# A change to a kernel

A Trainium2 kernel in raw Bass. Each change is traced through the code before it is run; then its result is given, and at the end why.

## The inputs

The reference program's inputs, by name, type and shape:

~~~text
x: float32 [4, 256, 256]
fside_BxS2xS2_0: float32 [4, 256, 256]
ctx_1024: float32 [4, 256, 128]
L0_attn_w_kv_a: float32 [256, 320]
L0_attn_q_a_gamma: float32 [192]
L0_attn_w_qb: float32 [192, 3072]
L0_attn_kv_a_gamma: float32 [64]
L0_attn_w_kvb: float32 [64, 4096]
L0_attn_w_o: float32 [2048, 256]
L0_ffn_router_w: float32 [32, 256]
L0_ffn_e_bias: float32 [32]
L0_ffn_W_gate: float32 [32, 256, 128]
L0_ffn_W_up: float32 [32, 256, 128]
L0_ffn_W_down: float32 [32, 128, 256]
L0_ffn_shared_gate: float32 [256, 256]
L0_ffn_shared_up: float32 [256, 256]
L0_ffn_shared_down: float32 [256, 256]
~~~

## The kernel

This version passes the check below. Parts that the changes do not touch are left out, as marked.

~~~python
from contextlib import ExitStack
import concourse.bass as bass
from concourse import mybir
ALU = mybir.AluOpType
ACT = mybir.ActivationFunctionType
AX = mybir.AxisListType
F32 = mybir.dt.float32
BF16 = mybir.dt.bfloat16
U32 = mybir.dt.uint32
P = 128
B, S, D = 4, 256, 256
NT = B * S // P
NJ = S // P
KD = D // P
NH, DN, DR, DV, QL, KL = 16, 128, 64, 128, 192, 64
DQK = KL + DR
HC = 4
GH = 4
NHU = B * NH
E, TOPK, NG, TKG = 32, 4, 8, 3
EG = E // NG
CAP = 40
SLOTS = E * CAP
NS = SLOTS // P
XG = 4
NG_E = E // XG
XR = 64
NPAIR = E // 2
W_TOK, W_WT, W_EX = D, D + 1, D + 1 + TOPK
XW = D + 1 + 2 * TOPK
NZ = 10
MIXED = (5, 6, 7)
FINISH = ("combine", 0), ("mix", 5), ("combine", 1), ("mix", 6), ("combine", 2), ("combine", 3), ("mix", 7), (
    "combine", 4)
I = 128
WE = 2 * KD * I + D
SM_SCALE = 1.0 / float(DN + DR) ** 0.5
EPS_LN, EPS_RMS, EPS_Q, QMAX = 1e-5, 1e-6, 1e-6, 127.0
ROUND = 12582912.0
NOSLOT = 4096.0
BANK_S, BANK_PT, BANK_O, BANK_Q, BANK_W = 0, 2, 3, 4, 5
NBANK = 8
PT_DVE = 0
C_ID, C_MASK, C_TRI, C_COS, C_SIN, C_I32, C_I8, C_SLOT0 = 0, 128, 256, 384, 512, 640, 672, 680
C_TOKEN = 712
NCONST = C_TOKEN + NT
C_EXPERT, C_MIXED = NCONST, NCONST + NPAIR
NLATE = NPAIR + len(MIXED) * P
SLOTS_A, SLOTS_B, SLOTS_C = 9, 10, 5
NHOME = SLOTS_A + SLOTS_B + SLOTS_C
CROSS_AND_ROUTE = (
# ... lines 52 to 56 left out
EVEN_SLOT = ("scores", 0, "norm", 1, "q", "probsT", 2, "qT", 3)
ODD_SLOT = ("norm", "scores", "rope", 0, "probsT", 1, "pv", 2, 3)
Y_AT, WX_AT, WX_FIRST = 19, 55, 11
PREP_AT = (5, 12)
FRONT_AT, FRONT_GAPS, FRONT_NEXT = (6, 36, 50), (0, 2, 5, 8), 4
FILL = (
# ... lines 63 to 71 left out
SCATTER_AFTER = ("x_qscale", "x_round", "x_qT", "x_mm", "x_smooth2", "x_scale2", "x_back2", "x_qscale2")
# ... lines 73 to 81 left out
    for p, at in zip((6, 7), PREP_AT):
# ... lines 83 to 85 left out
    for b, at in zip((1, 2, 3), FRONT_AT):
# ... lines 87 to 95 left out
    def late(kind, b):
        return ("scatter", b, int(kind[7:])) if kind.startswith("scatter") else (kind, b)
# ... lines 98 to 101 left out
        at = 4 * NH * (b + 1) + Y_AT
# ... lines 103 to 172 left out
ITEMS = {
# ... lines 174 to 186 left out
        self.at = {}
# ... lines 188 to 190 left out
        for step in steps:
# ... lines 192 to 205 left out
def decoder_layer(nc, x, fside, ctx_w, w_kv_a, q_gamma, w_qb, kv_gamma, w_kvb, w_o, router_w, e_bias,
# ... lines 207 to 209 left out
    xp_dram = nc.dram_tensor("expert_rows", (SLOTS, XW), F32, kind="Internal").ap()
    y_dram = nc.dram_tensor("expert_out", (E * XR, D), F32, kind="Internal").ap()
    with ExitStack() as stack:
        def sb(name, shape, dt=F32):
            return stack.enter_context(nc.sbuf_tensor(name, shape, dt))
        def sem(name):
            return stack.enter_context(nc.semaphore(name))
        psum = stack.enter_context(nc.psum_tensor("psum", [P, NBANK, 512], F32))
# ... lines 218 to 223 left out
        ones_bf = sb("ones_bf16", [P, P], BF16)
        xres = sb("x_residual", [P, NT, D])
        neg_half = sb("neg_half", [P, 1])
        pos_half = sb("pos_half", [P, 1])
        gam_q = sb("gamma_q", [P, QL])
        gam_kv = sb("gamma_kv", [P, KL])
        bias_e = sb("e_bias", [P, E])
        w_mo = sb("w_folded_out", [P, NH // 2, D])
        fs = sb("fside", [P, B, 2, D])
        cx = sb("ctx", [P, B, 2, I])
        rwT = sb("router_wT", [P, KD, E])
        shT = sb("shared_wT", [P, 3, KD, D])
        reg_a = sb("region_a", [P, 6912])
        reg_b = sb("region_b", [P, 8192])
        reg_c = sb("region_c", [P, 4096])
        reg_g = sb("region_g", [P, 4096])
        reg_h = sb("region_h", [P, 4096])
        wq0 = reg_a[:, 0:NH * DN].rearrange("p (h m) -> p h m", h=NH)
        wkq = reg_a[:, 2048:6144].rearrange("p (h m) -> p h m", h=NH)
        wo = reg_b[:, 0:4096].rearrange("p (h d) -> p h d", h=NH)
        qT = reg_b[:, 4096:6144].rearrange("p (c h t) -> p c h t", c=2, h=HC)
        wf0 = reg_c[:, 0:2048].rearrange("p (h m) -> p h m", h=NH)
        wf1 = reg_c[0:64, 2048:4096].rearrange("p (h m) -> p h m", h=NH)
        oT = reg_g[:, :].rearrange("p (b i t) -> p b i t", b=2, i=NH // 2)
        xpT = reg_g[:, 0:KD * (SLOTS + XR - CAP)].rearrange("p (k s) -> p k s", k=KD)
        kv = reg_h[:, 0:1024].rearrange("p (t m) -> p t m", t=NT)
        kT = reg_h[:, 1024:2048].rearrange("p (b m) -> p b m", b=B)
        qn0 = reg_h[:, 2048:3072].rearrange("p (t m) -> p t m", t=NT)
        qn1 = reg_h[0:64, 3072:4096].rearrange("p (t m) -> p t m", t=NT)
        rows = reg_h[:, 0:NS * D].rearrange("p (i d) -> p i d", i=NS)
        def ybuf(g):
            o = (NS * D + g * 2 * D) % (NG_E * 2 * D)
            return reg_h[:, o:o + 2 * D]
        def home(e):
            s = e % NHOME
            if s < SLOTS_A:
                r, o = reg_a, s * WE
            elif s < SLOTS_A + SLOTS_B:
                r, o = reg_b, (s - SLOTS_A) * WE
            else:
                r, o = reg_c, (s - SLOTS_A - SLOTS_B) * WE
            return r[:, o:o + WE]
        def gate_up_of(e):
            return home(e)[:, 0:2 * KD * I].rearrange("p (k m) -> p k m", k=KD)
        def down_of(e):
            return home(e)[:, 2 * KD * I:WE]
# ... lines 270 to 283 left out
        sq = reg_r[:, 1408:1664]
        qn = reg_r[:, 1664:1664 + 2 * QL].rearrange("p (i m) -> p i m", i=2)
        qa = reg_r[:, 0:1024].rearrange("p (i d) -> p i d", i=4)
        gu = reg_r[:, 1024:2048].rearrange("p (i d) -> p i d", i=4)
# ... lines 288 to 311 left out
        rden = sb("rden", [P, B, 3])
        sm = sb("smooth", [P, B, 36])
        qb = sb("q_bf16", [P, 4, D], BF16)
        qTs = sb("qT_bf16", [P, 4, D], BF16)
# ... lines 316 to 325 left out
        ohp = reg_rt[:, 2 * NJ * E:2 * NJ * E + 256]
        chosen = sb("chosen", [P, NT, E], BF16)
        slotf = sb("slot_f32", [P, 4, NJ * TOPK])
        scat = sb("slot_scatter", [P, NT, TOPK], U32)
        gath = sb("slot_gather", [P, NT, TOPK], U32)
        wtok = sb("token_weights", [P, NT, TOPK])
        h3T_flat = h3T[:].rearrange("p b k t -> p (b k t)")
        shw = h3T_flat[:, 0:1536].rearrange("p (i o d) -> p i o d", i=3, o=2)
        gbuf = reg_b[:, 0:2048].rearrange("p (n d) -> p n d", n=8)
        ld = {k: sem("ld_" + k) for k in ("consts", "x0", "x1", "x2", "x3", "wkva", "gam", "fs", "cx", "rw", "sh", "bias", "late", "meta")}
        ld_fold = [sem(f"ld_fold{i}") for i in range(2)]
        ld_rope_cols = [sem(f"ld_rope_cols{i}") for i in range(2)]
        ld_experts = [sem(f"ld_experts{g}") for g in range(E // XG)]
        ld_rows = [sem(f"ld_rows{i}") for i in range(NS // 2)]
        bank_filled = [sem(f"bank_filled{k}") for k in range(NBANK)]
        bank_emptied = [sem(f"bank_emptied{k}") for k in range(NBANK)]
        names = """consts_ready halves_ready zeros_ready padding_ready meta_zeroed onehot_ready
            ln_stats ln_rstd h_ready squares_ready rms_ready lat_ready
            scores_ready max_ready exp_done probs_normed probsT_done probsT_copied heads_done heads_copied
            rope_parts rope_added ratio_ready smooth_root smooth_ready scaledT_w inv_ready q_ready gate_tanh
            ratio2_ready smooth_root2 smooth_ready2 scaledT_a scaledT_c inv2_ready q2_ready
            chosen_ready weights_ready slots_ready gather_ready shared_tanh xp_zeroed expert_tanh combined out_stored
            dve_chain pool_chain""".split()
        sg = {n: sem(n) for n in names}
        scattered = [sem(f"scattered{b}") for b in range(B)]
        y_stored = [sem(f"y_stored{g}") for g in range(NG_E)]
        gathered = [sem(f"gathered{i}") for i in range(8)]
        block = stack.enter_context(nc.Block())
        def c_(o, n):
            return cst[:, o:o + n]
        ident = c_(C_ID, P)
        def bank(item):
            return psum[:, ring.at[item][0], :]
        def wait_empty(eng, item):
            k, before, _, _ = ring.at[item]
            if before:
                eng.wait_ge(bank_emptied[k], before)
        def wait_filled(eng, item):
            k, _, filled, _ = ring.at[item]
            eng.wait_ge(bank_filled[k], filled)
        def wait_emptied(eng, item):
            k, _, _, after = ring.at[item]
            eng.wait_ge(bank_emptied[k], after)
        def fills(ins, item):
            ins.then_inc(bank_filled[ring.at[item][0]], 1)
        def empties(ins, item):
            ins.then_inc(bank_emptied[ring.at[item][0]], 1)
        step_no = {}
        for step in steps:
            kind = "ln" if step[0] in ("ln1_stats", "x_stats", "r_stats") else step[0]
            step_no[step] = sum(1 for k in step_no.values() if k[0] == kind), kind
            step_no[step] = (kind, step_no[step][0])
        def nth(*step):
            return step_no[step][1]
        q_order = [step for step in steps if step[0] == "qT"]
        @block.sync
        def _(sp):
            def load_expert(e):
                s = ld_experts[e // XG]
                w = gate_up_of(e)
                sp.dma_start(w[:, :, 0:I], w_gate[e].rearrange("(k p) i -> p k i", p=P)).then_inc(s, 16)
                sp.dma_start(w[:, :, I:], w_up[e].rearrange("(k p) i -> p k i", p=P)).then_inc(s, 16)
                sp.dma_start(down_of(e), w_down[e]).then_inc(s, 16)
# ... lines 389 to 392 left out
            sp.dma_start(gam_q[:], q_gamma.partition_broadcast(P)).then_inc(ld["gam"], 16)
            sp.dma_start(gam_kv[:], kv_gamma.partition_broadcast(P)).then_inc(ld["gam"], 16)
            wqh = w_qb.rearrange("p (h m) -> p h m", h=NH)
            kvh = w_kvb.rearrange("p (h m) -> p h m", h=NH)
            woh = w_o.rearrange("(h p) d -> p h d", p=P)
            for i in range(2):
                hs = slice(i * NH // 2, (i + 1) * NH // 2)
                sp.dma_start(wkq[0:KL, hs], kvh[:, hs]).then_inc(ld_fold[i], 16)
                sp.dma_start(wq0[:, hs], wqh[0:P, hs, 0:DN]).then_inc(ld_fold[i], 16)
                sp.dma_start(wkq[KL:P, hs, 0:DN], wqh[P:QL, hs, 0:DN]).then_inc(ld_fold[i], 16)
                sp.dma_start(wo[:, hs], woh[:, hs]).then_inc(ld_fold[i], 16)
                sp.dma_start(wf0[:, hs, KL:], wqh[0:P, hs, DN:]).then_inc(ld_rope_cols[i], 16)
                sp.dma_start(wf1[:, hs, KL:], wqh[P:QL, hs, DN:]).then_inc(ld_rope_cols[i], 16)
            sp.dma_start(xres[:, 2:4, :], xt[1]).then_inc(ld["x1"], 16)
            sp.dma_start(xres[:, 4:6, :], xt[2]).then_inc(ld["x2"], 16)
            sp.dma_start(xres[:, 6:8, :], xt[3]).then_inc(ld["x3"], 16)
            sp.dma_start(fs[:], fside.rearrange("b (o p) d -> p b o d", p=P)).then_inc(ld["fs"], 16)
            sp.dma_start(cx[:], ctx_w.rearrange("b (o p) i -> p b o i", p=P)).then_inc(ld["cx"], 16)
            sp.dma_start(rw[0:E, :], router_w).then_inc(ld["rw"], 16)
            sp.dma_start(bias_e[:], e_bias.partition_broadcast(P)).then_inc(ld["bias"], 16)
            for i, w in enumerate((sh_gate, sh_up, sh_down)):
                sp.dma_start(shw[:, i], w.rearrange("(o p) d -> p o d", p=P)).then_inc(ld["sh"], 16)
            sp.wait_ge(sg["zeros_ready"], 1)
            xz = xp_dram.rearrange("(p a) d -> p (a d)", p=P)
            n = SLOTS * XW // P // NZ
            for i in range(NZ):
                sp.dma_start(xz[:, n * i:n * (i + 1)], zeros[:, 0:n]).then_inc(sg["xp_zeroed"], 16)
            for p in range(NH // 2):
                wait_emptied(sp, ("prepM", p))
            for e in range(SLOTS_A + 5):
                load_expert(e)
            wait_filled(sp, ("fused", NT - 1))
            for e in range(SLOTS_A + 8, SLOTS_A + SLOTS_B):
                load_expert(e)
# ... lines 427 to 432 left out
            wait_emptied(sp, ("h2", B - 1))
            sp.wait_ge(sg["meta_zeroed"], 1)
            sp.dma_start(late, consts[:, NCONST:NCONST + NLATE]).then_inc(ld["late"], 16)
            for b in range(B):
# ... lines 437 to 445 left out
            def store_outputs(i):
                wait_emptied(sp, ("dn", i))
                sp.dma_start(yv[:, 2 * i:2 * i + 2, :], ybuf(i).rearrange("p (i d) -> p i d", i=2)
                             ).then_inc(y_stored[i], 16)
# ... lines 450 to 458 left out
            for i, (_, t) in enumerate(FINISH):
                sp.wait_ge(sg["combined"], i + 1)
                sp.dma_start(ov[:, t, :], xres[:, t, :]).then_inc(sg["out_stored"], 16)
            sp.wait_ge(sg["out_stored"], 16 * NT)
        @block.tensor
        def _(pe):
            def mm(out_, lhsT, rhs, first=True, last=True):
                return nc.tensor.matmul(out_, lhsT, rhs, start=first, stop=last)
            def mm_halves(out_, lhsT, rhs, first=True, last=True):
                h = P // 2
                mm(out_[0:h], lhsT[:, 0:h], rhs, first, last)
                return mm(out_[h:P], lhsT[:, h:P], rhs, first, last)
            def turn(out_, in_, idn=None):
                return nc.tensor.transpose(out_, in_, ident if idn is None else idn)
            def bf(item):
                return bank(item).bitcast(BF16)
            for step in steps:
# ... lines 476 to 478 left out
                elif kind == "hT":
                    t, = a
                    pe.wait_ge(sg["h_ready"], nth("ln1_stats", t // NJ) + 1)
                    wait_empty(pe, step)
                    for k in range(KD):
# ... lines 484 to 495 left out
                elif kind == "latT":
# ... lines 497 to 500 left out
                    turn(bank(step)[:, P:2 * P], kv[:, t, :])
                    fills(turn(bank(step)[0:64, 2 * P:3 * P], qn[:, t % 2, P:QL]), step)
                elif kind == "prepT":
                    h, = a
                    if h % (NH // 2) == 0:
                        pe.wait_ge(ld_fold[h // (NH // 2)], 16 * 4)
                    wait_empty(pe, step)
                    turn(bank(step)[:, 0:P], wq0[:, h, :])
                    turn(bank(step)[:, P:2 * P], wkq[:, h, 0:DN])
                    fills(turn(bank(step)[:, 256:320], wkq[0:KL, h, DN:], ident[0:KL, 0:KL]), step)
                elif kind == "prepM":
                    p, = a
# ... lines 513 to 515 left out
                    for i in range(2):
                        w = wT[:, (2 * p + i) % 4, :]
                        wkT = w[:, P:P + KL]
                        mm_halves(bank(step)[:, i * KL:(i + 1) * KL], w[:, 0:P], wkT)
                        mm(bank(step)[0:64, 128 + i * KL:128 + (i + 1) * KL], w[:, P + KL:2 * P], wkT)
                    for i in range(2):
                        last = mm(bank(step)[i * KL:(i + 1) * KL, 256:512], wT[:, (2 * p + i) % 4, 256:320], wo[:, 2 * p + i, :])
                    fills(last, step)
                elif kind == "q":
                    t, c = a
                    if t < NJ:
                        for p in range(HC * c // 2, HC * (c + 1) // 2):
                            wait_emptied(pe, ("prepM", p))
                        pe.wait_ge(ld_rope_cols[HC * c // (NH // 2)], 32)
                    wait_emptied(pe, ("latT", t))
                    wait_empty(pe, step)
                    mm(bank(step), qn0[:, t, :], wf0[:, HC * c:HC * (c + 1), :], True, False)
                    fills(mm(bank(step), qn1[:, t, :], wf1[:, HC * c:HC * (c + 1), :], False, True), step)
                elif kind == "qT":
                    u = nth(*step)
                    pe.wait_ge(sg["rope_added"], u + 1)
                    wait_empty(pe, step)
                    for i in range(HC):
                        last = turn(bank(step)[:, i * P:(i + 1) * P], qs[:, u % 2, i * P:(i + 1) * P])
                    fills(last, step)
                elif kind == "attention":
                    for k in range(BANK_Q):
                        pe.wait_ge(bank_emptied[k], ring.before_attention[k])
                    pe.wait_ge(sg["consts_ready"], 1)
                elif kind == "scores":
                    hn, = a
                    b, n = hn // NH, hn % NH
                    if n == 0:
                        for j in range(NJ):
                            wait_emptied(pe, ("latT", NJ * b + j))
                    if n % HC == 0:
                        for j in range(NJ):
                            wait_emptied(pe, ("qT", NJ * b + j, n // HC))
                    if hn >= 2:
                        pe.wait_ge(sg["exp_done"], hn - 1)
                    o = psum[:, BANK_S + hn % 2, :]
                    q = qT[:, (hn // HC) % 2, n % HC, :]
                    mm(o[:, 0:P], id_bf[:], mask_bf[:], True, False)
                    mm(o[0:64, 0:64], q[:, 0:64], kT[:, b, 0:64], False, True)
                    mm(o[64:P, 0:P], q[:, 64:P], kT[:, b, 0:P], False, True)
                    mm(o[:, P:3 * P], q[:, P:2 * P], kT[:, b, :], True, False)
                    mm(o[:, 2 * P:3 * P], id_bf[:], mask_bf[:], False, True).then_inc(sg["scores_ready"], 1)
                elif kind == "probsT":
                    hn, = a
                    pe.wait_ge(sg["probs_normed"], hn + 1)
                    if hn >= 1:
                        pe.wait_ge(sg["probsT_copied"], hn)
                    for i in range(3):
                        last = turn(ps_pt[:, i * P:(i + 1) * P], probs[:, hn % 4, i * P:(i + 1) * P])
                    last.then_inc(sg["probsT_done"], 1)
                elif kind == "pv":
                    pr, = a
                    b = pr // (NH // 2)
                    pe.wait_ge(sg["probsT_copied"], 2 * pr + 2)
                    if pr % 2 == 0 and pr:
                        pe.wait_ge(sg["heads_copied"], pr // 2)
                    c0 = (pr % 2) * S
                    for i in range(2):
                        mm(ps_o[i * KL:(i + 1) * KL, c0:c0 + S], kv[:, 2 * b, 0:KL],
                           probsT[:, (2 * pr + i) % 4, 0:2 * P], True, False)
                    for i in range(2):
                        last = mm(ps_o[i * KL:(i + 1) * KL, c0 + P:c0 + S], kv[:, 2 * b + 1, 0:KL],
                                  probsT[:, (2 * pr + i) % 4, 2 * P:3 * P], False, True)
                    last.then_inc(sg["heads_done"], 1)
                elif kind == "tail":
# ... lines 586 to 588 left out
                elif kind in ("y_first", "y_last"):
                    t, = a
                    item = ("y", t)
                    n = NH // 2 - 2
                    quads = (NH // GH) * (t // NJ) + (NH // GH - 1 if kind == "y_first" else NH // GH)
                    pe.wait_ge(sg["heads_copied"], quads)
# ... lines 595 to 634 left out
                elif kind == "x_T":
                    b, = a
                    item = ("xT", b)
                    pe.wait_ge(sg["h_ready"], nth("x_stats", b) + 1)
                    wait_empty(pe, item)
                    for k in range(KD):
# ... lines 641 to 657 left out
                elif kind == "x_qT":
                    b, = a
                    item = ("xqT", b)
                    pe.wait_ge(sg["q_ready"], b + 1)
                    wait_empty(pe, item)
                    for i in range(4):
                        for k in range(KD):
                            o = (i // 2) * 512 + k * 256 + (i % 2) * P
                            last = turn(bf(item)[:, o:o + P], qb[:, i, k * P:(k + 1) * P], id_bf[:])
                    fills(last, item)
                    item = ("xb", b)
                    wait_empty(pe, item)
                    for j in range(NJ):
                        last = mm_halves(bank(item)[:, j * P:(j + 1) * P],
                                         sm[:, b, 10 + j:11 + j].broadcast_to([P, P]), ident)
                    fills(last, item)
                elif kind == "x_mm":
                    b, = a
                    item = ("h1", b)
                    wait_emptied(pe, ("xqT", b))
                    wait_empty(pe, item)
                    f = qTs[:].rearrange("p a d -> p (a d)")
                    for oh_ in range(2):
                        for k in range(KD):
                            w0 = 512 + k * 256 + oh_ * P
                            last = mm(bank(item)[:, oh_ * 256:(oh_ + 1) * 256], f[:, w0:w0 + P],
                                      f[:, k * 256:(k + 1) * 256], k == 0, k == KD - 1)
                    fills(last, item)
# ... lines 686 to 695 left out
                elif kind == "x_qT2":
                    b, = a
                    item = ("aqT", b)
                    pe.wait_ge(sg["q2_ready"], b + 1)
                    wait_empty(pe, item)
                    f = qb[:].rearrange("p a d -> p (a d)")
                    for i in range(4):
                        last = turn(bf(item)[:, i * P:(i + 1) * P], f[:, i * P:(i + 1) * P], id_bf[:])
                    fills(last, item)
                    item = ("wb", b)
                    wait_empty(pe, item)
                    for o in range(2):
                        last = mm_halves(bank(item)[:, o * P:(o + 1) * P],
                                         sm[:, b, 25 + o:26 + o].broadcast_to([P, P]), ident)
                    fills(last, item)
                elif kind == "x_mm2":
                    b, = a
                    item = ("h2", b)
                    wait_emptied(pe, ("aqT", b))
                    wait_empty(pe, item)
                    f = qTs[:].rearrange("p a d -> p (a d)")
                    for j in range(NJ):
                        last = mm(bank(item)[:, j * 256:(j + 1) * 256], f[:, j * P:(j + 1) * P], f[:, 256:512])
                    fills(last, item)
                elif kind == "r_T":
                    b, = a
                    item = ("h3T", b)
                    pe.wait_ge(sg["h_ready"], nth("r_stats", b) + 1)
                    wait_empty(pe, item)
                    for k in range(KD):
# ... lines 726 to 729 left out
                elif kind == "r_logit":
# ... lines 731 to 735 left out
                    for j in range(NJ):
                        for k in range(KD):
                            last = mm_halves(bank(item)[:, j * E:(j + 1) * E], h3T[:, b, k, j * P:(j + 1) * P],
                                      rwT[:, k, :], k == 0, k == KD - 1)
                    fills(last, item)
# ... lines 741 to 784 left out
                elif kind == "gate_up":
# ... lines 786 to 790 left out
                    if g == 0:
                        pe.wait_ge(sg["padding_ready"], 1)
                    wait_empty(pe, item)
                    for pair in range(XG // 2):
# ... lines 795 to 801 left out
                elif kind == "mix":
                    t, = a
                    pe.wait_ge(sg["onehot_ready"], NPAIR)
                    wait_emptied(pe, ("dn", NG_E - 1))
                    wait_empty(pe, step)
# ... lines 807 to 818 left out
                elif kind == "down":
# ... lines 820 to 823 left out
                    for pair in range(XG // 2):
                        for side in range(2):
                            e = g * XG + 2 * pair + side
                            c0 = pair * P + side * XR
                            last = mm(bank(item)[side * XR:(side + 1) * XR, pair * 256:(pair + 1) * 256],
                                      hET[:, g % 2, c0:c0 + XR], down_of(e))
                    fills(last, item)
        @block.scalar
        def _(act):
            def copy(out_, in_, scale=1.0):
                return nc.scalar.activation(out_, in_, ACT.Copy, scale=scale)
            for step in steps:
                kind, a = step[0], step[1:]
                if kind == "hT":
                    t, = a
                    wait_filled(act, step)
                    if t >= 2:
                        wait_filled(act, ("fused", t - 2))
                    empties(copy(hT_f[:, t % 2, :], bank(step)[:, 0:256]), step)
                elif kind == "fused":
                    t, = a
                    wait_filled(act, step)
                    if t >= 1:
                        act.wait_ge(sg["squares_ready"], t)
                        act.wait_ge(sg["lat_ready"], t)
                    nc.scalar.activation(sq[:, 0:QL], bank(step)[:, 0:QL], ACT.Square, scale=float(QL) ** -0.5,
                                         accum_out=ssq[:, t, 0:1])
                    nc.scalar.activation(sq[:, QL:QL + KL], bank(step)[:, QL:QL + KL], ACT.Square,
                                         scale=float(KL) ** -0.5, accum_out=ssq[:, t, 1:2]
                                         ).then_inc(sg["squares_ready"], 1)
                    empties(copy(fused_s, bank(step)[:, 0:QL + KL + DR]), step)
                elif kind == "latT":
                    t, = a
                    wait_filled(act, step)
                    copy(qn0[:, t, :], bank(step)[:, 0:P])
                    copy(kT[:, t // 2, (t % 2) * P:(t % 2 + 1) * P], bank(step)[:, P:2 * P])
                    empties(copy(qn1[:, t, :], bank(step)[0:64, 2 * P:3 * P]), step)
                elif kind == "prepT" and a[0] % 2 == 0:
                    h, = a
                    wait_filled(act, step)
                    if h >= 4:
                        wait_filled(act, ("prepM", h // 2 - 2))
                    empties(copy(wT[:, h % 4, :], bank(step)[:, 0:320]), step)
                elif kind == "q":
                    t, c = a
                    u = nth(*step)
                    wait_filled(act, step)
                    if u >= 2:
                        wait_filled(act, q_order[u - 2])
                    if u >= 2:
                        act.wait_ge(sg["rope_added"], u - 1)
                    empties(copy(qs[:, u % 2], bank(step), SM_SCALE), step)
                elif kind == "qT":
                    t, c = a
                    b = t // NJ
                    wait_filled(act, step)
                    C = (NH // HC) * b + c
                    if C >= 2:
                        act.wait_ge(sg["scores_ready"], HC * (C - 1))
                    empties(copy(qT[:, C % 2, :, (t % 2) * P:(t % 2 + 1) * P],
                                 bank(step).rearrange("p (h m) -> p h m", h=HC)), step)
                elif kind == "scores":
# ... lines 886 to 894 left out
                elif kind == "probsT" and a[0] % 2 != PT_DVE:
                    hn, = a
                    act.wait_ge(sg["probsT_done"], hn + 1)
                    if hn >= 4:
                        act.wait_ge(sg["heads_done"], hn // 2 - 1)
                    copy(probsT[:, hn % 4, :], ps_pt[:, 0:384]).then_inc(sg["probsT_copied"], 1)
                elif kind == "pv" and a[0] % 2 == 1:
                    pr, = a
# ... lines 903 to 960 left out
                elif kind == "x_scale2":
                    b, = a
                    act.wait_ge(sg["smooth_ready2"], b + 1)
                    wait_filled(act, ("xs", b))
                    copy(xsT[:, 0:256], gu[:, 3, :], sm[:, b, 22:23]).then_inc(sg["scaledT_a"], 1)
                elif kind == "x_qscale2":
                    b, = a
# ... lines 968 to 1027 left out
        def _(dve):
            v = nc.vector
            chain = [0]
            def link(ins):
                chain[0] += 1
                ins.then_inc(sg["dve_chain"], 1)
                dve.wait_ge(sg["dve_chain"], chain[0])
            def ln_stats(tag, b):
                for j in range(NJ):
                    link(v.bn_stats(stats[:, j, :], xres[:, NJ * b + j, :]))
                for j in range(NJ):
                    last = v.bn_aggr(mv[:, tag, NJ * b + j, :], stats[:, j, :])
                last.then_inc(sg["ln_stats"], 1)
            def ln_normalise(tag, b, i, dst):
                dve.wait_ge(sg["ln_rstd"], i + 1)
                for j in range(NJ):
                    t = NJ * b + j
                    last = v.tensor_scalar(dst(j), xres[:, t, :], mv[:, tag, t, 0:1], rstd[:, tag, t:t + 1],
                                           ALU.subtract, ALU.mult)
                last.then_inc(sg["h_ready"], 1)
            for step in steps:
                kind, a = step[0], step[1:]
                if kind == "setup":
                    v.memset(zeros, 0.0).then_inc(sg["zeros_ready"], 1)
                    link(v.memset(ones_bf[:], 1.0))
                elif kind == "ln1_stats":
# ... lines 1054 to 1056 left out
                elif kind == "ln1_norm":
# ... lines 1058 to 1062 left out
                    if b == 0:
                        dve.wait_ge(ld["consts"], 16)
                        v.tensor_copy(id_bf[:], ident)
                        v.tensor_copy(mask_bf[:], c_(C_MASK, P))
                        v.tensor_copy(tri_bf[:], c_(C_TRI, P)).then_inc(sg["consts_ready"], 1)
                elif kind == "latents":
                    t, = a
# ... lines 1070 to 1073 left out
                    if t >= 2:
                        wait_filled(dve, ("latT", t - 2))
                    v.scalar_tensor_tensor(qn[:, t % 2, :], fused_s[:, 0:QL], rrms[:, t, 0:1], gam_q[:],
                                           ALU.mult, ALU.mult)
                    v.scalar_tensor_tensor(kv[:, t, 0:KL], fused_s[:, QL:QL + KL], rrms[:, t, 1:2], gam_kv[:],
                                           ALU.mult, ALU.mult)
                    if t >= 1:
                        dve.wait_ge(sg["lat_ready"], t)
                    kp = fused_s[:, QL + KL:QL + KL + DR]
                    o = (t % NJ) * DR
                    v.tensor_tensor(kr[:, 0, :], kp, c_(C_COS + o, DR), ALU.mult)
                    link(v.tensor_tensor(kr[:, 1, :].rearrange("p (two x) -> p two x", two=2)[:, ::-1, :],
                                         kp.rearrange("p (two x) -> p two x", two=2),
                                         c_(C_SIN + o, DR).rearrange("p (two x) -> p two x", two=2), ALU.mult))
                    v.tensor_tensor(kv[:, t, KL:], kr[:, 0, :], kr[:, 1, :], ALU.add).then_inc(sg["lat_ready"], 1)
                elif kind == "prepT" and a[0] % 2 == 1:
                    h, = a
                    wait_filled(dve, step)
                    if h >= 4:
                        wait_filled(dve, ("prepM", h // 2 - 2))
                    empties(v.tensor_copy(wT[:, h % 4, :], bank(step)[:, 0:320]), step)
                elif kind == "prepM":
                    p, = a
                    wait_filled(dve, step)
                    pb = bank(step)
                    v.tensor_copy(wf0[:, 2 * p:2 * p + 2, 0:KL], pb[:, 0:128].rearrange("p (h m) -> p h m", h=2))
                    v.tensor_copy(wf1[:, 2 * p:2 * p + 2, 0:KL],
                                  pb[0:64, 128:256].rearrange("p (h m) -> p h m", h=2))
                    empties(v.tensor_copy(w_mo[:, p, :], pb[:, 256:512]), step)
                elif kind == "rope":
                    t, c = a
                    u = nth(*step)
                    wait_emptied(dve, ("q",) + a)
                    if u >= 2:
                        dve.wait_ge(sg["rope_added"], u - 1)
                    o = (t % NJ) * DR
                    qp = qs[:, u % 2].rearrange("p (h m) -> p h m", h=HC)[:, :, KL:]
                    v.tensor_tensor(
                        qr[:, u % 2].rearrange("p (h two x) -> p h two x", h=HC, two=2)[:, :, ::-1, :],
                        qp.rearrange("p h (two x) -> p h two x", two=2),
                        c_(C_SIN + o, DR).rearrange("p (o two x) -> p o two x", o=1, two=2
                                                    ).broadcast_to([P, HC, 2, DR // 2]), ALU.mult)
                    v.tensor_tensor(qp, qp,
                                    c_(C_COS + o, DR).rearrange("p (o x) -> p o x", o=1).broadcast_to([P, HC, DR]),
                                    ALU.mult).then_inc(sg["rope_parts"], 1)
                elif kind == "norm":
# ... lines 1120 to 1126 left out
                elif kind == "scores":
                    hn, = a
                    dve.wait_ge(sg["scores_ready"], hn + 1)
                    s = psum[:, BANK_S + hn % 2, :]
                    v.tensor_reduce(nmax[:, hn, 0:1], s[:, 0:P], AX.X, ALU.max, negate=True)
                    v.tensor_reduce(nmax[:, hn, 1:2], s[:, P:3 * P], AX.X, ALU.max, negate=True
                                    ).then_inc(sg["max_ready"], 1)
                elif kind == "probsT":
# ... lines 1135 to 1140 left out
                elif kind == "y_add":
# ... lines 1142 to 1145 left out
                    if t == NT - 1:
                        v.memset(xpT[:, :, SLOTS:], 0.0).then_inc(sg["padding_ready"], 1)
                elif kind == "wx":
                    b, = a
# ... lines 1150 to 1174 left out
                elif kind == "x_smooth":
                    b, = a
                    dve.wait_ge(sg["smooth_root"], b + 1)
                    link(v.tensor_scalar(sm[:, b, 6:8], sm[:, b, 4:6], EPS_Q, None, ALU.max))
                    v.reciprocal(sm[:, b, 8:10], sm[:, b, 6:8]).then_inc(sg["smooth_ready"], 1)
                    wait_emptied(dve, ("fsT", b))
                    if b >= 1:
# ... lines 1182 to 1186 left out
                elif kind == "x_back":
# ... lines 1188 to 1194 left out
                    link(v.tensor_scalar(sm[:, b, 10:14], sm[:, b, 10:14], EPS_Q, 1.0 / QMAX, ALU.max, ALU.mult))
                    v.reciprocal(sm[:, b, 14:18], sm[:, b, 10:14]).then_inc(sg["inv_ready"], 1)
                elif kind == "x_round":
                    b, = a
# ... lines 1199 to 1221 left out
                elif kind == "x_smooth2":
                    b, = a
                    dve.wait_ge(sg["smooth_root2"], b + 1)
                    link(v.tensor_scalar(sm[:, b, 21:22], sm[:, b, 20:21], EPS_Q, None, ALU.max))
                    v.reciprocal(sm[:, b, 22:23], sm[:, b, 21:22]).then_inc(sg["smooth_ready2"], 1)
                    wait_filled(dve, ("ws", b))
                    v.tensor_scalar(wsT[:, 0:256], cxT[:], sm[:, b, 21:22], None, ALU.mult
                                    ).then_inc(sg["scaledT_c"], 1)
                elif kind == "x_back2":
# ... lines 1231 to 1235 left out
                    link(v.tensor_scalar(sm[:, b, 23:27], sm[:, b, 23:27], EPS_Q, 1.0 / QMAX, ALU.max, ALU.mult))
                    v.reciprocal(sm[:, b, 27:31], sm[:, b, 23:27]).then_inc(sg["inv2_ready"], 1)
                elif kind == "x_round2":
                    b, = a
# ... lines 1240 to 1245 left out
                elif kind == "x_mm2":
# ... lines 1247 to 1257 left out
                    if b == B - 1:
                        v.memset(meta, 0.0).then_inc(sg["meta_zeroed"], 1)
                elif kind == "r_stats":
                    b, = a
# ... lines 1262 to 1380 left out
                    empties(v.scalar_tensor_tensor(es[:, 1, :], es[:, 0, :], 1.0, bank(("sg", b)),
                                                   ALU.add, ALU.mult), ("sg", b))
# ... lines 1383 to 1423 left out
                elif kind == "onehot":
# ... lines 1425 to 1427 left out
                    v.tensor_scalar(onehot[:, i, :], late[:, NPAIR:], meta[:, i, 0:1], wsel[:, TOPK, i:i + 1],
                                    ALU.is_equal, ALU.mult).then_inc(sg["onehot_ready"], 1)
                elif kind == "mix":
                    t, = a
# ... lines 1432 to 1449 left out
        def _(pool):
            g = nc.gpsimd
            chain = [0]
            def link(ins):
                chain[0] += 1
                ins.then_inc(sg["pool_chain"], 1)
                pool.wait_ge(sg["pool_chain"], chain[0])
            for step in steps:
                kind, a = step[0], step[1:]
                if kind == "setup":
                    g.memset(neg_half[:], -0.5).then_inc(sg["halves_ready"], 1)
                    g.memset(pos_half[:], 0.5).then_inc(sg["halves_ready"], 1)
                    pool.wait_ge(sg["halves_ready"], 2)
                elif kind in ("ln1_stats", "x_stats", "r_stats"):
                    b, = a
                    tag = ("ln1_stats", "x_stats", "r_stats").index(kind)
                    tt = slice(NJ * b, NJ * (b + 1))
                    pool.wait_ge(sg["ln_stats"], nth(*step) + 1)
                    link(g.tensor_scalar(vtmp[:, tag, tt], mv[:, tag, tt, 1], EPS_LN, None, ALU.add))
                    g.tensor_tensor(rstd[:, tag, tt], vtmp[:, tag, tt], neg_half[:].broadcast_to([P, NJ]), ALU.pow
                                    ).then_inc(sg["ln_rstd"], 1)
                elif kind == "fused":
                    t, = a
                    pool.wait_ge(sg["squares_ready"], t + 1)
                    link(g.tensor_scalar(weps[:, t, :], ssq[:, t, :], EPS_RMS, None, ALU.add))
                    g.tensor_tensor(rrms[:, t, :], weps[:, t, :], neg_half[:].broadcast_to([P, 2]), ALU.pow
                                    ).then_inc(sg["rms_ready"], 1)
                elif kind == "rope":
                    u = nth(*step)
                    pool.wait_ge(sg["rope_parts"], u + 1)
                    qp = qs[:, u % 2].rearrange("p (h m) -> p h m", h=HC)[:, :, KL:]
                    g.tensor_tensor(qp, qp, qr[:, u % 2].rearrange("p (h x) -> p h x", h=HC), ALU.add
                                    ).then_inc(sg["rope_added"], 1)
                elif kind == "x_T":
                    b, = a
                    pool.wait_ge(sg["ratio_ready"], b + 1)
                    g.tensor_tensor(sm[:, b, 4:6], sm[:, b, 2:4], pos_half[:].broadcast_to([P, 2]), ALU.pow
                                    ).then_inc(sg["smooth_root"], 1)
                elif kind == "x_gate":
                    b, = a
                    pool.wait_ge(sg["ratio2_ready"], b + 1)
                    g.tensor_tensor(sm[:, b, 20:21], sm[:, b, 19:20], pos_half[:], ALU.pow
                                    ).then_inc(sg["smooth_root2"], 1)
                elif kind == "r_choose":
                    b, = a
                    pool.wait_ge(sg["chosen_ready"], b + 1)
                    h = h3[:, b % 2]
                    g.tensor_copy(h[:, :, W_TOK:W_WT], c_(C_TOKEN + NJ * b, NJ).rearrange("p (j o) -> p j o", o=1))
                    link(g.tensor_copy(h[:, :, W_EX:], tif[:]))
                elif kind == "scatter":
                    b, i = a
                    if i == 0:
                        pool.wait_ge(sg["slots_ready"], b + 1)
                        if b == 0:
                            pool.wait_ge(sg["xp_zeroed"], 16 * NZ)
                    j, k = i // TOPK, i % TOPK
                    g.indirect_dma_start(
# ... lines 1507 to 1509 left out
                elif kind == "gather":
                    t, = a
                    if t == 0:
                        pool.wait_ge(sg["gather_ready"], B)
                        for i in range(NG_E):
                            pool.wait_ge(y_stored[i], 16)
                    if t >= 2:
                        pool.wait_ge(sg["combined"], FINISH.index(("combine", t - 2)) + 1)
                    for k in range(TOPK):
                        n = (t % 2) * TOPK + k
                        g.indirect_dma_start(
                            out=gbuf[:, n, :], out_offset=None, in_=y_dram,
                            in_offset=bass.IndirectOffsetOnAxis(ap=gath[:, t, k:k + 1], axis=0),
                            bounds_check=E * XR - 1, oob_is_err=False).then_inc(gathered[n], 16)
def shape_constants():
    import numpy as np
# ... lines 1526 to 1544 left out
_INS = ['x', 'fside_BxS2xS2_0', 'ctx_1024', 'L0_attn_w_kv_a', 'L0_attn_q_a_gamma', 'L0_attn_w_qb',
        'L0_attn_kv_a_gamma', 'L0_attn_w_kvb', 'L0_attn_w_o', 'L0_ffn_router_w', 'L0_ffn_e_bias', 'L0_ffn_W_gate',
        'L0_ffn_W_up', 'L0_ffn_W_down', 'L0_ffn_shared_gate', 'L0_ffn_shared_up', 'L0_ffn_shared_down']
def kernel(**inputs):
# ... lines 1549 to 1556 left out
    for name, a in given.items():
        arrays[f"in_{name}_dram"] = a
        args.append(nc.dram_tensor(f"in_{name}_dram", a.shape, _mybir.dt.from_np(a.dtype), kind="ExternalInput").ap())
    args.append(nc.dram_tensor("out_0_dram", (B, S, D), F32, kind="ExternalOutput").ap())
# ... lines 1561 to 1564 left out
~~~

## The check

Each version is built for the chip and then run in the instruction-level simulator with its race detector on. The run must end, and the outputs must be finite and agree with the reference within bounds. A version can fail by a data race, a semaphore race, a deadlock, NaN or inf, wrong values, a read of memory that it has not written, or a refusal by the build. The simulator fills memory that was never written with NaN and refuses most reads of bytes that still belong to an earlier tile.

## Change 1, to the kernel above

~~~diff
--- before.py
+++ after.py
@@ -243,13 +243,13 @@
         wo = reg_b[:, 0:4096].rearrange("p (h d) -> p h d", h=NH)
         qT = reg_b[:, 4096:6144].rearrange("p (c h t) -> p c h t", c=2, h=HC)
         wf0 = reg_c[:, 0:2048].rearrange("p (h m) -> p h m", h=NH)
-        wf1 = reg_c[0:64, 2048:4096].rearrange("p (h m) -> p h m", h=NH)
+        wf1 = reg_c[:, 2048:4096].rearrange("p (h m) -> p h m", h=NH)
         oT = reg_g[:, :].rearrange("p (b i t) -> p b i t", b=2, i=NH // 2)
         xpT = reg_g[:, 0:KD * (SLOTS + XR - CAP)].rearrange("p (k s) -> p k s", k=KD)
         kv = reg_h[:, 0:1024].rearrange("p (t m) -> p t m", t=NT)
         kT = reg_h[:, 1024:2048].rearrange("p (b m) -> p b m", b=B)
         qn0 = reg_h[:, 2048:3072].rearrange("p (t m) -> p t m", t=NT)
-        qn1 = reg_h[0:64, 3072:4096].rearrange("p (t m) -> p t m", t=NT)
+        qn1 = reg_h[:, 3072:4096].rearrange("p (t m) -> p t m", t=NT)
         rows = reg_h[:, 0:NS * D].rearrange("p (i d) -> p i d", i=NS)
         def ybuf(g):
             o = (NS * D + g * 2 * D) % (NG_E * 2 * D)
@@ -339,7 +339,7 @@
         ld_rows = [sem(f"ld_rows{i}") for i in range(NS // 2)]
         bank_filled = [sem(f"bank_filled{k}") for k in range(NBANK)]
         bank_emptied = [sem(f"bank_emptied{k}") for k in range(NBANK)]
-        names = """consts_ready halves_ready zeros_ready padding_ready meta_zeroed onehot_ready
+        names = """consts_ready halves_ready zeros_ready tail_rows_zero padding_ready meta_zeroed onehot_ready
             ln_stats ln_rstd h_ready squares_ready rms_ready lat_ready
             scores_ready max_ready exp_done probs_normed probsT_done probsT_copied heads_done heads_copied
             rope_parts rope_added ratio_ready smooth_root smooth_ready scaledT_w inv_ready q_ready gate_tanh
@@ -402,7 +402,7 @@
                 sp.dma_start(wkq[KL:P, hs, 0:DN], wqh[P:QL, hs, 0:DN]).then_inc(ld_fold[i], 16)
                 sp.dma_start(wo[:, hs], woh[:, hs]).then_inc(ld_fold[i], 16)
                 sp.dma_start(wf0[:, hs, KL:], wqh[0:P, hs, DN:]).then_inc(ld_rope_cols[i], 16)
-                sp.dma_start(wf1[:, hs, KL:], wqh[P:QL, hs, DN:]).then_inc(ld_rope_cols[i], 16)
+                sp.dma_start(wf1[0:KL, hs, KL:], wqh[P:QL, hs, DN:]).then_inc(ld_rope_cols[i], 16)
             sp.dma_start(xres[:, 2:4, :], xt[1]).then_inc(ld["x1"], 16)
             sp.dma_start(xres[:, 4:6, :], xt[2]).then_inc(ld["x2"], 16)
             sp.dma_start(xres[:, 6:8, :], xt[3]).then_inc(ld["x3"], 16)
@@ -527,6 +527,8 @@
                         for p in range(HC * c // 2, HC * (c + 1) // 2):
                             wait_emptied(pe, ("prepM", p))
                         pe.wait_ge(ld_rope_cols[HC * c // (NH // 2)], 32)
+                    if nth(*step) == 0:
+                        pe.wait_ge(sg["tail_rows_zero"], 2)
                     wait_emptied(pe, ("latT", t))
                     wait_empty(pe, step)
                     mm(bank(step), qn0[:, t, :], wf0[:, HC * c:HC * (c + 1), :], True, False)
@@ -556,8 +558,7 @@
                     o = psum[:, BANK_S + hn % 2, :]
                     q = qT[:, (hn // HC) % 2, n % HC, :]
                     mm(o[:, 0:P], id_bf[:], mask_bf[:], True, False)
-                    mm(o[0:64, 0:64], q[:, 0:64], kT[:, b, 0:64], False, True)
-                    mm(o[64:P, 0:P], q[:, 64:P], kT[:, b, 0:P], False, True)
+                    mm(o[:, 0:P], q[:, 0:P], kT[:, b, 0:P], False, True)
                     mm(o[:, P:3 * P], q[:, P:2 * P], kT[:, b, :], True, False)
                     mm(o[:, 2 * P:3 * P], id_bf[:], mask_bf[:], False, True).then_inc(sg["scores_ready"], 1)
                 elif kind == "probsT":
@@ -668,8 +669,8 @@
                     item = ("xb", b)
                     wait_empty(pe, item)
                     for j in range(NJ):
-                        last = mm_halves(bank(item)[:, j * P:(j + 1) * P],
-                                         sm[:, b, 10 + j:11 + j].broadcast_to([P, P]), ident)
+                        last = mm(bank(item)[:, j * P:(j + 1) * P],
+                                  sm[:, b, 10 + j:11 + j].broadcast_to([P, P]), ident)
                     fills(last, item)
                 elif kind == "x_mm":
                     b, = a
@@ -705,8 +706,8 @@
                     item = ("wb", b)
                     wait_empty(pe, item)
                     for o in range(2):
-                        last = mm_halves(bank(item)[:, o * P:(o + 1) * P],
-                                         sm[:, b, 25 + o:26 + o].broadcast_to([P, P]), ident)
+                        last = mm(bank(item)[:, o * P:(o + 1) * P],
+                                  sm[:, b, 25 + o:26 + o].broadcast_to([P, P]), ident)
                     fills(last, item)
                 elif kind == "x_mm2":
                     b, = a
@@ -857,7 +858,7 @@
                     wait_filled(act, step)
                     copy(qn0[:, t, :], bank(step)[:, 0:P])
                     copy(kT[:, t // 2, (t % 2) * P:(t % 2 + 1) * P], bank(step)[:, P:2 * P])
-                    empties(copy(qn1[:, t, :], bank(step)[0:64, 2 * P:3 * P]), step)
+                    empties(copy(qn1[0:KL, t, :], bank(step)[0:64, 2 * P:3 * P]), step)
                 elif kind == "prepT" and a[0] % 2 == 0:
                     h, = a
                     wait_filled(act, step)
@@ -1097,7 +1098,7 @@
                     wait_filled(dve, step)
                     pb = bank(step)
                     v.tensor_copy(wf0[:, 2 * p:2 * p + 2, 0:KL], pb[:, 0:128].rearrange("p (h m) -> p h m", h=2))
-                    v.tensor_copy(wf1[:, 2 * p:2 * p + 2, 0:KL],
+                    v.tensor_copy(wf1[0:KL, 2 * p:2 * p + 2, 0:KL],
                                   pb[0:64, 128:256].rearrange("p (h m) -> p h m", h=2))
                     empties(v.tensor_copy(w_mo[:, p, :], pb[:, 256:512]), step)
                 elif kind == "rope":
@@ -1460,6 +1461,9 @@
                     g.memset(neg_half[:], -0.5).then_inc(sg["halves_ready"], 1)
                     g.memset(pos_half[:], 0.5).then_inc(sg["halves_ready"], 1)
                     pool.wait_ge(sg["halves_ready"], 2)
+                    g.memset(reg_c[KL:P, 2048:4096], 0.0).then_inc(sg["tail_rows_zero"], 1)
+                    g.memset(reg_h[KL:P, 3072:4096], 0.0).then_inc(sg["tail_rows_zero"], 1)
+                    pool.wait_ge(sg["tail_rows_zero"], 2)
                 elif kind in ("ln1_stats", "x_stats", "r_stats"):
                     b, = a
                     tag = ("ln1_stats", "x_stats", "r_stats").index(kind)
~~~

### Trace

1. Hunks in order.
- `wf1` and `qn1` widen from 64 to 128 partitions, on the same columns of `reg_c` (2048:4096) and `reg_h` (3072:4096).
- New semaphore `tail_rows_zero`.
- The rope-column DMA writes `wf1[0:KL, hs, KL:]`.
- PE step `q`: the first one waits `tail_rows_zero >= 2`; the second matmul now contracts over 128 partitions.
- PE step `scores`: two half matmuls become one into `o[:, 0:P]`, banks 0 and 1.
- `x_qT` and `x_qT2`: `mm_halves` becomes `mm` into items `xb` and `wb`, from `sm` columns 10, 11 and 25, 26.
- ACT `latT` writes `qn1[0:KL, t, :]`.
- DVE `prepM` writes `wf1[0:KL, ...]`.
- Pool `setup`: two memsets of partitions 64:128, each incrementing `tail_rows_zero`, then a Pool wait for 2.

2. Shapes of the writers. `KL = 64`, `QL = 192`. The DMA source `wqh[P:QL, hs, DN:]` is [64, 8, 64]; the destination `wf1[0:64, hs, 64:]` is [64, 8, 64], since 2048 / 16 = 128 columns per head. ACT copies `bank(step)[0:64, 256:384]` to `qn1[0:64, t, :]`, [64, 128], with 1024 / 8 = 128 columns per tile. DVE copies [64, 2, 64] to `wf1[0:64, 2p:2p+2, 0:64]`. All three write exactly the bytes they wrote before.

3. Does the wider `q` matmul read unwritten bytes? `mm(bank(step), qn1[:, t, :], wf1[:, HC*c:HC*(c+1), :], False, True)` has lhsT [128, 128] and rhs [128, 4, 128], output 512 fp32 columns, one bank. For t = 0, c = 0 it reads `reg_h` columns 3072:3200 and `reg_c` columns 2048:2560. For t = 3, c = 1 it reads 3456:3584 and 2560:3072. For t = 7, c = 3 it reads 3968:4096 and 3584:4096. Partitions 64:128 of all these lie inside `reg_c[KL:P, 2048:4096]` and `reg_h[KL:P, 3072:4096]`, the two memset ranges. Both sides are zero there, so the extra 64 rows add 0 × 0 and no NaN enters.

4. Ordering of memset and read. Each memset carries its own `then_inc(sg["tail_rows_zero"], 1)`, so the values run 0, 1, 2 and stop. `nth(*step)` counts earlier steps of the same kind, so it is 0 for the first `q` step, where `pe.wait_ge(sg["tail_rows_zero"], 2)` stands before both matmuls. Every later `q` step is issued behind that wait. Can different increments meet the wait? There are only two, and 2 needs both. Nothing clears the semaphore. The Pool `setup` branch waits only on its own increments, so no cycle forms with PE. The position of `setup` in `steps` comes from `plan`, which is partly left out; the printed use of `neg_half` in Pool's `ln1_stats` needs it first.

5. Legality of the memsets. GpSimd writes SBUF, fp32, 64 partitions starting at 64, one dimension along the row. No PSUM operand is involved. The neighbour before is `pool.wait_ge(sg["halves_ready"], 2)`. The two memsets touch different tensors and read nothing. The Trainium skill, "GPSIMD Engine Reference", warns that consecutive Pool instructions are no barrier between the Q7 cores; the wait for 2 that follows holds later Pool work until both have completed. Semaphore count: 14 + 2 + 2 + 8 + 5 + 8 + 8 = 47, about 47 named signals, and 4 + 8 + 8 = 20, roughly 114 against the 256 on the core, of which some are reserved.

6. Who else writes those bytes, and is each ordered against the memsets?
- `reg_c` columns 2048:4096: `home(e)` with `WE = 2*2*128 + 256 = 768` places experts 19 to 23 at columns 0:3840 on all partitions. The printed loads cover e = 0..13 (`reg_a`, then `reg_b` columns 0:3840) and e = 17, 18 (`reg_b`). The loads into `reg_c` are left out. They overwrite `wf0` and `wf1`, so they follow the last `q` matmul's reads, and that matmul follows the wait of step 4. The new reads of partitions 64:128 belong to the same instruction as the old reads of 0:64, so the same completion covers them.
- `reg_h` columns 3072:4096: `kv`, `kT`, `qn0` end at 3072, `rows` at `NS * D` = 2560. `ybuf(0)` is 2560:3072, `ybuf(1)` 3072:3584, `ybuf(2)` 3584:4096, `ybuf(3)` wraps to 0. These are filled from the `dn` banks by a writer that is left out; `dn` is filled by PE in `down`, after all `q` steps.
- Early DMAs into `wf0` and `wf1` use columns 0:2048, or partitions 0:64. They are disjoint from the memset bytes.
No printed writer disturbs the zeros before the last `q` step (t = 7, c = 3).

7. Scores, accumulation flags. The Trainium skill, "PSUM — Partial Sum Buffer", states that a first matmul clears the written-bits of the bank on the quadrants it writes, not the data, and that a matmul without that flag adds where bits are set. For hn = 0, bank 0: the mask matmul (start) clears bits and writes columns 0:128 on all four quadrants. The new matmul adds `q[:, 0:128].T @ kT[:, b, 0:128]` on the same columns. The third (start) clears bits again and writes 128:384; columns 0:128 keep their finished data. The fourth adds the mask on 256:384. hn = 1 does the same in bank 1, and hn = 63 uses bank 1 with b = 3. The sequence is sound.

8. Scores, values. The new block is partitions 0:64, columns 64:128: queries 0..63 against keys 64..127, which held the mask alone and now hold mask plus score. Does it disturb `tensor_reduce(nmax[:, hn, 0:1], s[:, 0:P], ...)`? The mask constant is in `shape_constants`, left out. The printed code already relies on mask plus a full score block: columns 256:384 get `q[:, P:2*P]` against `kT[:, b, P:2*P]` plus the same `mask_bf`. The mask therefore has to dominate a score of this size, and the new block is suppressed in the same way. The operands `q[:, 0:P]` and `kT[:, b, 0:P]` were all read before, under `wait_emptied(pe, ("qT", ...))` and `("latT", ...)`. The removed matmuls carried no wait or increment; `scores_ready` stays on the last matmul, and the Trainium skill, "TensorE: Matmul & The Clock Gate", states that matmuls start and end in program order.

9. Broadcast matmuls. lhsT is `sm[:, b, 10+j:11+j].broadcast_to([P, P])`, fp32, step 0, now 128 columns; rhs `ident`; output [128, 128], start and stop set. j = 0 writes columns 0:128, j = 1 clears the bank's bits and writes 128:256, with nothing accumulating. Each output row m is the transposed column, identical to what the two halves gave. Is a 128-column step-0 stationary legal? It is within the 128×128 stationary size, the partitions come from dim 0, and fast weight load is not triggered for fp32. `fills(last, item)` still fires once per item, so bank counts are unchanged. `wb` with o = 0, 1 mirrors this.

10. Weighing. No printed line yields a race, an unwritten read, a cycle or changed values. The riskiest new access is the read of partitions 64:128 of `qn1` and `wf1` by the `q` matmul; it is closed by the two memsets and `pe.wait_ge(sg["tail_rows_zero"], 2)`. Residual risk lies in the left-out expert loads into `reg_c` and a builder check on the full-width broadcast operand. The forecast is a pass.

Verdict before the run: it passes the check (chance of passing: 88 in 100).

### Result

The version passed the check. It also gave the right result on a Trainium2 chip.

## Why change 1 passed

A near version failed with a data race:

~~~text
RaceCondition: Serialization hazard (Pool instruction with Q7 core 0 writing SBUF partitions 64-79 then Pool instruction with Q7 core 4 writing SBUF partitions 64-79): the earlier instruction is Pool instruction #8 and engine Pool is only synchronized with Pool instructions through #6 when the current instruction issues; two Q7 cores both reading, or both writing, the same 16 SBUF partitions at the same time can corrupt data and hang the Pool engine (seen on trn2 hardware). Make the Pool engine wait for the earlier instruction's completion before it issues the current one.
Earlier instruction:
[cut]
~~~

From that version to this one:

~~~diff
--- before.py
+++ after.py
@@ -1464,4 +1464,5 @@
                     g.memset(reg_c[KL:P, 2048:4096], 0.0).then_inc(sg["tail_rows_zero"], 1)
                     g.memset(reg_h[KL:P, 3072:4096], 0.0).then_inc(sg["tail_rows_zero"], 1)
+                    pool.wait_ge(sg["tail_rows_zero"], 2)
                 elif kind in ("ln1_stats", "x_stats", "r_stats"):
                     b, = a
~~~

The tightest place is the Pool queue just after the two new memsets. `g.memset(reg_h[KL:P, 3072:4096], 0.0)` starts at partition 64. The near version lacks `pool.wait_ge(sg["tail_rows_zero"], 2)`, so Pool issued on with no wait on its own queue for that memset to complete.

The message names Pool instruction #8 as the earlier one, written by Q7 core 0 on partitions 64-79, with Pool synchronized only through #6. That is likely the second memset, the earlier wait being `pool.wait_ge(sg["halves_ready"], 2)`. The later instruction, core 4 on the same partitions, is likely the full-width `g.tensor_scalar(vtmp[:, tag, tt], ...)`.

The deciding rule comes from the message: two Q7 cores may not both write, or both read, the same 16 partitions at once. The message speaks of partitions, not of shared bytes. The page named in step 5 states that consecutive Pool instructions are no barrier between cores.

The added wait holds Pool until both memsets complete. The other risk, the `q` matmul reading partitions 64:128, is closed by `pe.wait_ge(sg["tail_rows_zero"], 2)`. The chip run gave the right result; no chip run of the near version is shown.

The trace in hindsight. Steps 4 and 5 decided it. Step 5 named `pool.wait_ge(sg["tail_rows_zero"], 2)` as holding later Pool work, though not the write-against-write rule of the message. Step 10 ranked the `q` read as riskiest instead.

Step 5 counts one too few: "about 47 named signals" is 48 with `tail_rows_zero`, so "roughly 114" is 115 printed semaphores, still under the 256 on the core, of which some are reserved.

Steps that rested on left-out lines: 4 (the place of `setup` in `plan`), 6 (expert loads into `reg_c`, the `ybuf` writer) and 8 (the mask constant). The pass settles these for the check. It also settles the doubt over the 128-column broadcast stationary, which the build accepted and the chip ran correctly.

To carry over. When a change adds a GpSimd write that starts above partition 0, check that Pool waits for its completion, or drains, before the next Pool instruction in which a different Q7 core writes the same 16 partitions, even if that instruction writes another tensor and the consuming engine already has its own wait.
